# Attention score tiles re-laid out block-major with the fully masked block skipped, and the softmax pipeline lag shortened by one step

A Trainium2 kernel in Tile, reviewed for correctness before it was run.

## The reference

~~~python
import numpy as np
import jax
import jax.numpy as jnp
def _softmax(x, axis=-1):
    return jax.nn.softmax(x, axis=axis)
def _gelu(x):
    return jax.nn.gelu(x, approximate=True)
def _silu(x):
    return jax.nn.silu(x)
def _sigmoid(x):
    return jax.nn.sigmoid(x)
def _layernorm(x, axis=-1, eps=1e-05):
    m = jnp.mean(x, axis=axis, keepdims=True)
    v = jnp.var(x, axis=axis, keepdims=True)
    return (x - m) / jnp.sqrt(v + eps)
def _scatter_add(tgt, idx, src, axis=0):
    return tgt.at[idx].add(src)
def _segment_sum(src, seg, n):
    return jax.ops.segment_sum(src, seg, n)
kernel_name = 'mk_prb_d2_jaxref_r4_923ec0'
def setup_inputs(seed: int=0):
    np.random.seed(seed)
    _w = jnp.asarray
    def _L0_attn_setup():
        import jax, jax.numpy as jnp
        import numpy as np
        B, T, D, H = (2, 512, 512, 16)
        DH = D // H
        ROPE_BASE = 10000.0
        def _rope(x, cos, sin):
            x0 = x[..., 0::2]
            x1 = x[..., 1::2]
            r0 = cos * x0 - sin * x1
            r1 = sin * x0 + cos * x1
            return jnp.stack((r0, r1), axis=-1).reshape(x.shape)
        key = jax.random.key(seed)
        ks = jax.random.split(key, 5)
        s = D ** (-0.5)
        return {'X': jax.random.normal(ks[0], (B, T, D), dtype=jnp.float32), 'Wq': jax.random.normal(ks[1], (D, D), dtype=jnp.float32) * s, 'Wk': jax.random.normal(ks[2], (D, D), dtype=jnp.float32) * s, 'Wv': jax.random.normal(ks[3], (D, D), dtype=jnp.float32) * s, 'Wo': jax.random.normal(ks[4], (D, D), dtype=jnp.float32) * s}
    _L0_attn_in = _L0_attn_setup()
    def _L0_ffn_setup():
        import jax, jax.numpy as jnp
        import numpy as np
        DIM_IN = 512
        DIM_HIDDEN = 2048
        key = jax.random.key(seed)
        k_x, k_g, k_u, k_d = jax.random.split(key, 4)
        s_in = 1.0 / np.sqrt(DIM_IN)
        s_hid = 1.0 / np.sqrt(DIM_HIDDEN)
        x = jax.random.normal(k_x, (4, 512, DIM_IN), dtype=jnp.float32)
        w_gate = jax.random.uniform(k_g, (DIM_HIDDEN, DIM_IN), jnp.float32, -s_in, s_in)
        w_up = jax.random.uniform(k_u, (DIM_HIDDEN, DIM_IN), jnp.float32, -s_in, s_in)
        w_down = jax.random.uniform(k_d, (DIM_IN, DIM_HIDDEN), jnp.float32, -s_hid, s_hid)
        return {'x': x, 'w_gate': w_gate, 'w_up': w_up, 'w_down': w_down}
    _L0_ffn_in = _L0_ffn_setup()
    def _L1_attn_setup():
        import jax, jax.numpy as jnp
        import numpy as np
        D_MODEL = 512
        N_HEADS = 16
        HEAD_DIM = D_MODEL // N_HEADS
        BATCH = 2
        SEQ = 512
        def apply_rope(x):
            b, h, t, d = x.shape
            half = d // 2
            pos = jnp.arange(t, dtype=x.dtype)[:, None]
            inv_freq = 1.0 / 10000.0 ** (jnp.arange(half, dtype=x.dtype) / half)
            angles = pos * inv_freq[None, :]
            sin = jnp.sin(angles)[None, None]
            cos = jnp.cos(angles)[None, None]
            x1, x2 = (x[..., :half], x[..., half:])
            return jnp.concatenate([x1 * cos - x2 * sin, x1 * sin + x2 * cos], axis=-1)
        key = jax.random.key(seed)
        ks = jax.random.split(key, 5)
        scale = 1.0 / np.sqrt(D_MODEL)
        x = jax.random.normal(ks[0], (BATCH, SEQ, D_MODEL), dtype=jnp.float32)
        Wq = jax.random.normal(ks[1], (D_MODEL, D_MODEL), dtype=jnp.float32) * scale
        Wk = jax.random.normal(ks[2], (D_MODEL, D_MODEL), dtype=jnp.float32) * scale
        Wv = jax.random.normal(ks[3], (D_MODEL, D_MODEL), dtype=jnp.float32) * scale
        Wo = jax.random.normal(ks[4], (D_MODEL, D_MODEL), dtype=jnp.float32) * scale
        return {'x': x, 'Wq': Wq, 'Wk': Wk, 'Wv': Wv, 'Wo': Wo}
    _L1_attn_in = _L1_attn_setup()
    def _L1_ffn_setup():
        import jax, jax.numpy as jnp
        import numpy as np
        HIDDEN = 512
        INTER = 1408
        B, S = (2, 512)
        def _ternary(key, shape):
            return jax.random.randint(key, shape, -1, 2).astype(jnp.float32)
        key = jax.random.key(seed)
        ks = jax.random.split(key, 7)
        x = jax.random.normal(ks[0], (B, S, HIDDEN), dtype=jnp.float32)
        gate_w = _ternary(ks[1], (INTER, HIDDEN))
        up_w = _ternary(ks[2], (INTER, HIDDEN))
        down_w = _ternary(ks[3], (HIDDEN, INTER))
        gate_s = jax.random.uniform(ks[4], (INTER,), minval=0.01, maxval=0.1, dtype=jnp.float32)
        up_s = jax.random.uniform(ks[5], (INTER,), minval=0.01, maxval=0.1, dtype=jnp.float32)
        down_s = jax.random.uniform(ks[6], (HIDDEN,), minval=0.01, maxval=0.1, dtype=jnp.float32)
        return {'x': x, 'gate_w': gate_w, 'up_w': up_w, 'down_w': down_w, 'gate_s': gate_s, 'up_s': up_s, 'down_s': down_s}
    _L1_ffn_in = _L1_ffn_setup()
    _d = {'L0_attn_X': _L0_attn_in['X'], 'L0_attn_Wq': _L0_attn_in['Wq'], 'L0_attn_Wk': _L0_attn_in['Wk'], 'L0_attn_Wv': _L0_attn_in['Wv'], 'L0_attn_Wo': _L0_attn_in['Wo'], 'L0_ffn_w_gate': _L0_ffn_in['w_gate'], 'L0_ffn_w_up': _L0_ffn_in['w_up'], 'L0_ffn_w_down': _L0_ffn_in['w_down'], 'L1_attn_Wq': _L1_attn_in['Wq'], 'L1_attn_Wk': _L1_attn_in['Wk'], 'L1_attn_Wv': _L1_attn_in['Wv'], 'L1_attn_Wo': _L1_attn_in['Wo'], 'L1_ffn_gate_w': _L1_ffn_in['gate_w'], 'L1_ffn_up_w': _L1_ffn_in['up_w'], 'L1_ffn_down_w': _L1_ffn_in['down_w'], 'L1_ffn_gate_s': _L1_ffn_in['gate_s'], 'L1_ffn_up_s': _L1_ffn_in['up_s'], 'L1_ffn_down_s': _L1_ffn_in['down_s']}
    _x0 = _d['L0_attn_X']
    _d['L0_attn_X'] = jax.random.normal(jax.random.fold_in(jax.random.key(seed), 1), (2, 1024, 512), dtype=_x0.dtype)
    del _x0
    return _d
def reference(L0_attn_X, L0_attn_Wq, L0_attn_Wk, L0_attn_Wv, L0_attn_Wo, L0_ffn_w_gate, L0_ffn_w_up, L0_ffn_w_down, L1_attn_Wq, L1_attn_Wk, L1_attn_Wv, L1_attn_Wo, L1_ffn_gate_w, L1_ffn_up_w, L1_ffn_down_w, L1_ffn_gate_s, L1_ffn_up_s, L1_ffn_down_s):
    def _L0_attn_ref(X, Wq, Wk, Wv, Wo):
        import jax, jax.numpy as jnp
        import numpy as np
        B, T, D, H = (2, 512, 512, 16)
        DH = D // H
        ROPE_BASE = 10000.0
        def _rope(x, cos, sin):
            x0 = x[..., 0::2]
            x1 = x[..., 1::2]
            r0 = cos * x0 - sin * x1
            r1 = sin * x0 + cos * x1
            return jnp.stack((r0, r1), axis=-1).reshape(x.shape)
        b, t, d = X.shape
        Q = X @ Wq.T
        K = X @ Wk.T
        V = X @ Wv.T
        Qh = Q.reshape(b, t, H, DH).transpose(0, 2, 1, 3)
        Kh = K.reshape(b, t, H, DH).transpose(0, 2, 1, 3)
        Vh = V.reshape(b, t, H, DH).transpose(0, 2, 1, 3)
        theta = ROPE_BASE ** (-2.0 * jnp.arange(DH // 2, dtype=jnp.float32) / DH)
        angles = jnp.arange(t, dtype=jnp.float32)[:, None] * theta[None, :]
        cos = jnp.cos(angles).astype(X.dtype)
        sin = jnp.sin(angles).astype(X.dtype)
        Qr = _rope(Qh, cos, sin)
        Kr = _rope(Kh, cos, sin)
        scores = jnp.einsum('bhqd,bhkd->bhqk', Qr, Kr) * DH ** (-0.5)
        causal = jnp.triu(jnp.ones((t, t), dtype=bool), 1)
        scores = jnp.where(causal, jnp.finfo(scores.dtype).min, scores)
        pattern = jax.nn.softmax(scores, axis=-1)
        heads = jnp.einsum('bhqk,bhkd->bqhd', pattern, Vh).reshape(b, t, d)
        return heads @ Wo.T
    def _L0_ffn_ref(x, w_gate, w_up, w_down):
        import jax, jax.numpy as jnp
        import numpy as np
        DIM_IN = 512
        DIM_HIDDEN = 2048
        gate = jnp.einsum('bsd,hd->bsh', x, w_gate)
        up = jnp.einsum('bsd,hd->bsh', x, w_up)
        gated = jax.nn.silu(gate) * up
        return jnp.einsum('bsh,dh->bsd', gated, w_down)
    def _L1_attn_ref(x, Wq, Wk, Wv, Wo):
        import jax, jax.numpy as jnp
        import numpy as np
        D_MODEL = 512
        N_HEADS = 16
        HEAD_DIM = D_MODEL // N_HEADS
        BATCH = 2
        SEQ = 512
        def apply_rope(x):
            b, h, t, d = x.shape
            half = d // 2
            pos = jnp.arange(t, dtype=x.dtype)[:, None]
            inv_freq = 1.0 / 10000.0 ** (jnp.arange(half, dtype=x.dtype) / half)
            angles = pos * inv_freq[None, :]
            sin = jnp.sin(angles)[None, None]
            cos = jnp.cos(angles)[None, None]
            x1, x2 = (x[..., :half], x[..., half:])
            return jnp.concatenate([x1 * cos - x2 * sin, x1 * sin + x2 * cos], axis=-1)
        b, t, _ = x.shape
        def proj(W):
            y = jnp.einsum('btd,ed->bte', x, W)
            return y.reshape(b, t, N_HEADS, HEAD_DIM).transpose(0, 2, 1, 3)
        q = apply_rope(proj(Wq))
        k = apply_rope(proj(Wk))
        v = proj(Wv)
        scores = jnp.einsum('bhqd,bhkd->bhqk', q, k) / np.sqrt(HEAD_DIM)
        causal = jnp.tril(jnp.ones((t, t), dtype=bool))
        scores = jnp.where(causal[None, None], scores, -jnp.inf)
        attn = jax.nn.softmax(scores, axis=-1)
        out = jnp.einsum('bhqk,bhkd->bhqd', attn, v)
        out = out.transpose(0, 2, 1, 3).reshape(b, t, D_MODEL)
        return jnp.einsum('btd,ed->bte', out, Wo)
    def _L1_ffn_ref(x, gate_w, up_w, down_w, gate_s, up_s, down_s):
        import jax, jax.numpy as jnp
        import numpy as np
        HIDDEN = 512
        INTER = 1408
        B, S = (2, 512)
        def _ternary(key, shape):
            return jax.random.randint(key, shape, -1, 2).astype(jnp.float32)
        b, s, h = x.shape
        xf = x.reshape(b * s, h)
        g = jnp.einsum('th,ih->ti', xf, gate_w) * gate_s
        u = jnp.einsum('th,ih->ti', xf, up_w) * up_s
        hdn = jax.nn.silu(g) * u
        out = jnp.einsum('ti,hi->th', hdn, down_w) * down_s
        return out.reshape(b, s, -1)
    x = L0_attn_X
    xn = _layernorm(x, axis=-1)
    x = x + _L0_attn_ref(xn, L0_attn_Wq, L0_attn_Wk, L0_attn_Wv, L0_attn_Wo) + _L0_ffn_ref(xn, L0_ffn_w_gate, L0_ffn_w_up, L0_ffn_w_down)
    xn = _layernorm(x, axis=-1)
    x = x + _L1_attn_ref(xn, L1_attn_Wq, L1_attn_Wk, L1_attn_Wv, L1_attn_Wo) + _L1_ffn_ref(xn, L1_ffn_gate_w, L1_ffn_up_w, L1_ffn_down_w, L1_ffn_gate_s, L1_ffn_up_s, L1_ffn_down_s)
    return x
_drawn_inputs = setup_inputs
def setup_inputs(seed=0):
    import zlib
    import numpy as np
    out = dict(_drawn_inputs(seed))
    spreads = {}
    factors = {}
    for name, (base, spread) in spreads.items():
        noise = np.random.default_rng([zlib.crc32(name.encode()), seed]).standard_normal(out[name].shape)
        drawn = base * np.exp(spread * noise) if base else spread * noise
        out[name] = jnp.asarray(drawn.astype(out[name].dtype))
    for name, factor in factors.items():
        out[name] = (out[name] * factor).astype(out[name].dtype)
    return out
~~~

## The kernel before

This version passed the check below.

~~~python
from contextlib import ExitStack
import numpy as np
import concourse.bass as bass
import concourse.tile as tile
from concourse import mybir
from concourse.bass import ts
from concourse.masks import make_identity
from concourse._compat import with_exitstack
F32 = mybir.dt.float32
AF = mybir.ActivationFunctionType
ALU = mybir.AluOpType
AX = mybir.AxisListType
PSUM = bass.MemoryType.PSUM
DRAM = bass.MemoryType.DRAM
P = 128
B, T, D, H = 2, 1024, 512, 16
DH = D // H
NT = B * T
TB = 512
QC = T // P
DC = D // P
HG = P // DH
NG = H // HG
QB = 256
NQB = T // QB
SQ = 32
NSQ = QB // SQ
EPS = 1e-5
SCALE = DH ** -0.5
MASKED = -(2.0 ** 100)
HIDDEN = (2048 // P, 1408 // P)
SLICE = 4
LAG = 6
SWAP = ([d ^ 1 for d in range(DH)], [(d + DH // 2) % DH for d in range(DH)])
@with_exitstack
def two_layers(ctx: ExitStack, tc: tile.TileContext, x_in, attn_w, ffn_w, ffn_s, rope, out):
    nc = tc.nc
    ctx.enter_context(tc.manual_schedule())
    def pool(name, bufs, space=None):
        return ctx.enter_context(tc.tile_pool(name=name, bufs=bufs, **({"space": space} if space else {})))
    const = pool("const", 1)
    xp = pool("xp", 1)
    wqk_p = pool("wqk", 1)
    wv_p = pool("wv", 1)
    wo_p = pool("wo", 2)
    tab_p = pool("tab", 1)
    wgu_p = pool("wgu", 2)
    wd_p = pool("wd", SLICE)
    hp = pool("hp", 2 * SLICE)
    qk_p = pool("qk", 2)
    op = pool("op", 2)
    tp = pool("tp", 2 * (LAG + 1))
    acc_p = pool("acc", 2)
    mb_p = pool("mb", 2)
    tmp = pool("tmp", 2)
    small = pool("small", 2)
    dram = pool("dram", 4, DRAM)
    xd = pool("xd", 1, DRAM)
    p_st = pool("p_st", 2, PSUM)
    p_av = pool("p_av", 1, PSUM)
    p_m = pool("p_m", 3, PSUM)
    ident = const.tile([P, P], F32, tag="ident", name="ident")
    make_identity(nc, ident)
    eps = const.tile([P, 1], F32, tag="eps", name="eps")
    nc.gpsimd.memset(eps, EPS)
    ones = const.tile([P, DH], F32, tag="ones", name="ones")
    nc.gpsimd.memset(ones, 1.0)
    gate_s, up_s, down_s = ffn_s
    gs = const.tile([P, gate_s.shape[1]], F32, tag="gs", name="gs")
    us = const.tile([P, up_s.shape[1]], F32, tag="us", name="us")
    ds_ = const.tile([P, D], F32, tag="ds", name="ds")
    phases = [(layer, b) for layer in range(2) for b in range(B)]
    x_mid = [xd.tile([P, D], F32, tag=f"xm{t}", name=f"xm{t}") for t in range(NT // P)]
    x, xnT, oT, qkT, v, tables = {}, {}, {}, {}, {}, {}
    def source(ph, t):
        layer, b = phases[ph]
        return x_in[ts(b * QC + t, P), :] if layer == 0 else x_mid[b * QC + t]
    stats, raw_x = {}, {}
    def load_raw(ph, t):
        if ph == 0:
            raw_x[ph, t] = x[ph, t]
            return
        raw_x[ph, t] = tmp.tile([P, D], F32, tag="xs", name=f"xr{ph}_{t}")
        nc.sync.dma_start(out=raw_x[ph, t], in_=source(ph, t))
    def ln_stats(ph, t):
        tb, q = divmod(t, 4)
        if q == 0:
            stats[ph, tb] = small.tile([P, 4, 2], F32, tag="mv", name=f"mv{ph}_{tb}")
        st = small.tile([P, 6], F32, tag="st", name=f"st{ph}_{t}")
        nc.vector.bn_stats(st, raw_x.pop((ph, t)))
        nc.vector.bn_aggr(stats[ph, tb][:, q, :], st)
        if q == 3:
            rstd = small.tile([P, 4], F32, tag="rstd", name=f"rstd{ph}_{tb}")
            nc.scalar.activation(rstd, stats[ph, tb][:, :, 1], AF.Sqrt, bias=eps)
            nc.vector.reciprocal(rstd, rstd)
            stats[ph, tb] = (stats[ph, tb], rstd)
    normed = {}
    def ln_scale(ph, t):
        tb, q = divmod(t, 4)
        mv, rstd = stats[ph, tb]
        s = raw_x.pop((ph, t))
        n = tmp.tile([P, D], F32, tag="xs", name=f"xn{t}") if ph == 0 else s
        nc.vector.tensor_scalar(n, s, mv[:, q, 0:1], rstd[:, q : q + 1], ALU.subtract, ALU.mult)
        normed[ph, t] = n
    def ln_transpose(ph, t):
        tb, q = divmod(t, 4)
        if q == 0:
            xnT[ph, tb] = xp.tile([P, DC, TB], F32, tag=f"xnT{tb}", name=f"xnT{ph}_{tb}")
        s = normed.pop((ph, t))
        tr = p_m.tile([P, DC, P], F32, tag="m", name=f"tr{ph}_{t}")
        for c in range(DC):
            nc.tensor.transpose(tr[:, c, :], s[:, ts(c, P)], ident)
        nc.scalar.copy(xnT[ph, tb][:, :, ts(q, P)], tr)
    def load_wqk(ph, g, which):
        layer, _ = phases[ph]
        w = wqk_p.tile([P, DC, P], F32, tag=f"w{which}", name=f"w{which}{ph}_{g}")
        src = attn_w[layer]["qk".index(which)]
        nc.sync.dma_start(out=w, in_=src[:, ts(g, P)].rearrange("(c p) e -> p c e", p=P))
        wqk[ph, g, which] = w
    wqk = {}
    def project_qk(ph, g, which, half):
        layer, b = phases[ph]
        name = f"{which}{ph}_{g}"
        if half == 0:
            qkT[ph, g, which] = (wqk[ph, g, which], qk_p.tile([P, T], F32, tag=which, name=f"{name}T"))
        w, dst = qkT[ph, g, which]
        cos, sin = tables[ph]
        ps = p_m.tile([P, TB], F32, tag="m", name=f"ps_{name}_{half}")
        for c in range(DC):
            nc.tensor.matmul(ps, w[:, c, :], xnT[ph, half][:, c, :], start=(c == 0), stop=(c == DC - 1))
        if half == 1 and (ph, g) != (len(phases) - 1, NG - 1):
            load_wqk(*((ph, g + 1) if g + 1 < NG else (ph + 1, 0)), which)
        raw = tmp.tile([P, TB], F32, tag="raw", name=f"raw_{name}_{half}")
        swapped = tmp.tile([P, TB], F32, tag="swapped", name=f"sw_{name}_{half}")
        nc.scalar.activation(raw, ps, AF.Copy, scale=SCALE if which == "q" else 1.0)
        nc.vector.stream_shuffle(swapped, raw, SWAP[layer])
        cols = ts(half, TB)
        nc.gpsimd.tensor_tensor(raw, raw, cos[:, cols], ALU.mult)
        nc.vector.tensor_tensor(swapped, swapped, sin[:, cols], ALU.mult)
        nc.gpsimd.tensor_tensor(dst[:, cols], raw, swapped, ALU.add)
        if (g, which, half) == (NG - 1, "q", 1) and ph + 1 < len(phases):
            load_tables(ph + 1)
    def load_tables(ph):
        layer, b = phases[ph]
        if b > 0:
            tables[ph] = tables[ph - 1]
            return
        ts_ = []
        for n, name in enumerate(("cos", "sin")):
            t = tab_p.tile([P, T], F32, tag=name, name=f"{name}{layer}")
            nc.sync.dma_start(out=t, in_=rope[layer, n])
            ts_.append(t)
        tables[ph] = ts_
    wv = {}
    def load_wv(ph):
        layer, _ = phases[ph]
        wv[ph] = wv_p.tile([P, DC, D], F32, tag="wv", name=f"wv{ph}")
        nc.sync.dma_start(out=wv[ph], in_=attn_w[layer][2].rearrange("(c p) e -> p c e", p=P))
    def project_v(ph, t):
        ps = p_m.tile([P, D], F32, tag="m", name=f"ps_v{ph}_{t}")
        for c in range(DC):
            nc.tensor.matmul(
                ps, xnT[ph, t // 4][:, c, ts(t % 4, P)], wv[ph][:, c, :], start=(c == 0), stop=(c == DC - 1)
            )
        v[ph, t] = xp.tile([P, D], F32, tag=f"v{t}", name=f"v{ph}_{t}")
        nc.scalar.copy(v[ph, t], ps)
        if t == QC - 1 and ph + 1 < len(phases):
            load_wv(ph + 1)
    parts = {}
    def load_x(ph, t):
        layer, b = phases[ph]
        x[ph, t] = xp.tile([P, D], F32, tag=f"x{t}", name=f"x{ph}_{t}")
        nc.sync.dma_start(out=x[ph, t], in_=source(ph, t))
        parts[ph, t] = -(-HIDDEN[layer] // SLICE) + NG
    def onto_x(ph, t, ps):
        layer, b = phases[ph]
        xt = x[ph, t]
        nc.vector.tensor_tensor(xt, ps, xt, ALU.add)
        parts[ph, t] -= 1
        if parts[ph, t] == 0:
            row = b * QC + t
            nc.sync.dma_start(out=x_mid[row] if layer == 0 else out[ts(row, P), :], in_=xt)
            if ph + 1 < len(phases):
                fill.at(now[0] + 1, 0.0, lambda: load_x(ph + 1, t))
    wo = {}
    def load_wo(ph, g):
        layer, _ = phases[ph]
        wo[ph, g] = wo_p.tile([P, D], F32, tag="wo", name=f"wo{ph}_{g}")
        nc.sync.dma_start(out=wo[ph, g], in_=attn_w[layer][3][ts(g, P), :])
    def output(ph, g, t):
        ps = p_m.tile([P, D], F32, tag="m", name=f"ps_o{ph}_{g}_{t}")
        nc.tensor.matmul(ps, oT[ph, g][:, ts(t, P)], wo[ph, g], start=True, stop=True)
        if t == 0 and (ph, g) != (len(phases) - 1, NG - 1):
            load_wo(*((ph, g + 1) if g + 1 < NG else (ph + 1, 0)))
        onto_x(ph, t, ps)
    hT, wd, wgu = {}, {}, {}
    hidden_order = [(ph, k) for ph, (layer, _) in enumerate(phases) for k in range(HIDDEN[layer])]
    def load_gu(ph, k):
        layer, _ = phases[ph]
        for name, src in zip("gu", ffn_w[layer]):
            w = wgu_p.tile([P, DC, P], F32, tag=f"w{name}", name=f"w{name}{ph}_{k}")
            nc.sync.dma_start(out=w, in_=src[:, ts(k, P)].rearrange("(c p) h -> p c h", p=P))
            wgu[ph, k, name] = w
    def hidden(ph, k, tb):
        layer, b = phases[ph]
        ps = {}
        def product(name):
            ps[name] = p_m.tile([P, TB], F32, tag="m", name=f"{name}{ph}_{k}_{tb}")
            for c in range(DC):
                nc.tensor.matmul(
                    ps[name], wgu[ph, k, name][:, c, :], xnT[ph, tb][:, c, :], start=(c == 0), stop=(c == DC - 1)
                )
        def gate():
            n = hidden_order.index((ph, k)) + 1
            if tb == 0:
                if 1 < n < len(hidden_order):
                    load_gu(*hidden_order[n])
                wd[ph, k] = wd_p.tile([P, D], F32, tag="wd", name=f"wd{ph}_{k}")
                nc.sync.dma_start(out=wd[ph, k], in_=ffn_w[layer][2][ts(k, P), :])
            product("g")
            h = hT[ph, k, tb] = hp.tile([P, TB], F32, tag="hT", name=f"hT{ph}_{k}_{tb}")
            nc.scalar.activation(h, ps["g"], AF.Silu, scale=1.0 if layer == 0 else gs[:, k : k + 1])
        def up():
            if tb == 1 and layer == 1:
                nc.gpsimd.tensor_tensor(wd[ph, k], wd[ph, k], ds_, ALU.mult)
            product("u")
            h = hT[ph, k, tb]
            if layer == 0:
                nc.vector.tensor_tensor(h, ps["u"], h, ALU.mult)
            else:
                nc.vector.scalar_tensor_tensor(h, ps["u"], us[:, k : k + 1], h, ALU.mult, ALU.mult)
        return gate, up
    def down(ph, ks, t):
        ps = p_m.tile([P, D], F32, tag="m", name=f"d{ph}_{ks[0]}_{t}")
        for k in ks:
            nc.tensor.matmul(
                ps, hT[ph, k, t // 4][:, ts(t % 4, P)], wd[ph, k], start=(k == ks[0]), stop=(k == ks[-1])
            )
        onto_x(ph, t, ps)
    class Run:
        def __init__(self, ph, g, qb):
            self.ph, self.g, self.qb = ph, g, qb
            self.name = f"{ph}_{g}_{qb}"
            self.steps = qb + 1
            self.s, self.acc = {}, [None, None]
        def scores(self, n):
            qT, kT = qkT[self.ph, self.g, "q"][1], qkT[self.ph, self.g, "k"][1]
            last = n == self.steps - 1
            st = [p_st.tile([P, 2, 4, P], F32, tag="st", name=f"sc{self.name}_{n}_{h2}") for h2 in range(2)]
            for k in range(2):
                off = 1 if last and k == 1 else 0
                for j in range(HG):
                    rows = slice(j * DH, (j + 1) * DH)
                    nc.tensor.matmul(
                        st[j // 2][:, j % 2, 2 * k + off : 2 * k + 2, :],
                        kT[rows, ts(2 * n + k, P)],
                        qT[rows, self.qb * QB + off * P : (self.qb + 1) * QB],
                        start=True,
                        stop=True,
                    )
            if n == 0:
                self.rmax = small.tile([P, NQB, 2, 2, 2, NSQ], F32, tag="rmax", name=f"rmax{self.name}")
            for h2 in range(2):
                s = self.s[n, h2] = tp.tile([P, 2, 4, P], F32, tag="s", name=f"s{self.name}_{n}_{h2}")
                if last:
                    nc.scalar.copy(s[:, :, 0:2, :], st[h2][:, :, 0:2, :])
                    nc.scalar.copy(s[:, :, 3, :], st[h2][:, :, 3, :])
                else:
                    nc.scalar.copy(s, st[h2])
        def mask(self, n):
            for h2 in range(2):
                s = self.s[n, h2]
                nc.gpsimd.memset(s[:, :, 2, :], MASKED)
                for blk in (0, 3):
                    d = s[:, :, blk, :]
                    nc.gpsimd.affine_select(
                        out=d,
                        in_=d,
                        compare_op=ALU.is_ge,
                        fill=MASKED,
                        base=0,
                        pattern=[[0, 2], [1, P]],
                        channel_multiplier=-1,
                    )
        def blocks(self, n, h2):
            nc.vector.tensor_reduce(
                self.rmax[:, n, h2].rearrange("p j k b -> p (j k b)"),
                self.s[n, h2].rearrange("p j b q -> p (j b q)").rearrange("p (b s) -> p b s", s=SQ),
                AX.X,
                ALU.max,
                apply_transpose=True,
            )
            if (n, h2) == (self.steps - 1, 1):
                self.m1 = small.tile([P, 2, 2, NSQ], F32, tag="m1", name=f"m1_{self.name}")
                two = small.tile([P, NQB, 4, NSQ], F32, tag="two", name=f"two{self.name}")
                flat = self.rmax.rearrange("p n h j k b -> p n (h j) k b")
                nc.vector.tensor_tensor(
                    two[:, : self.steps], flat[:, : self.steps, :, 0, :], flat[:, : self.steps, :, 1, :], ALU.max
                )
                nc.vector.tensor_reduce(
                    self.m1.rearrange("p h j b -> p (h j b)"),
                    two[:, : self.steps].rearrange("p n h b -> p (h b) n"),
                    AX.X,
                    ALU.max,
                )
        def maxima(self):
            tr = p_m.tile([HG * NSQ, P], F32, tag="m", name=f"mtr{self.name}")
            nc.tensor.transpose(tr, self.m1.rearrange("p h j b -> p (h j b)"), ident)
            m2 = small.tile([HG * NSQ, SQ], F32, tag="m2", name=f"m2_{self.name}")
            nc.vector.tensor_reduce(m2, tr.rearrange("c (a p) -> c p a", p=SQ), AX.X, ALU.max)
            md = dram.tile([HG * NSQ, SQ], F32, tag="md", name=f"md{self.name}")
            nc.sync.dma_start(out=md, in_=m2)
            self.mb = mb_p.tile([P, HG, QB], F32, tag="mb", name=f"mb{self.name}")
            nc.sync.dma_start(
                out=self.mb.rearrange("p j q -> p (j q)"),
                in_=md.rearrange("c s -> (c s)").partition_broadcast(P),
            )
        def exps(self, n):
            for h2 in range(2):
                s = self.s[n, h2].rearrange("p j (k b) q -> p j k (b q)", k=2)
                m = self.mb[:, 2 * h2 : 2 * h2 + 2, :].unsqueeze(2).to_broadcast([P, 2, 2, QB])
                nc.vector.tensor_tensor(s, s, m, ALU.subtract)
                nc.scalar.activation(s, s, AF.Exp)
        def summed(self, n, h2):
            e = self.s[n, h2].rearrange("p j (k b) q -> p k j (b q)", k=2)
            if n == 0:
                self.acc[h2] = acc_p.tile([P, 2, QB], F32, tag=f"acc{h2}", name=f"acc{self.name}_{h2}")
                nc.gpsimd.tensor_tensor(self.acc[h2], e[:, 0], e[:, 1], ALU.add)
                return
            for k in range(2):
                nc.gpsimd.tensor_tensor(self.acc[h2], self.acc[h2], e[:, k], ALU.add)
        def weighted(self, n):
            if n == 0:
                self.av = p_av.tile([P, 2, QB], F32, tag="av", name=f"av{self.name}")
            last = n == self.steps - 1
            for k in range(2):
                off = 1 if last and k == 1 else 0
                for j in range(HG):
                    head = self.g * HG + j
                    nc.tensor.matmul(
                        self.av[j * DH : (j + 1) * DH, 0, off * P :],
                        v[self.ph, 2 * n + k][:, ts(head, DH)],
                        self.s[n, j // 2][:, j % 2, 2 * k + off : 2 * k + 2, :].rearrange("p b q -> p (b q)"),
                        start=(n == 0 and k == 0),
                        stop=(last and k == 1),
                    )
        def total(self):
            for j in range(HG):
                nc.tensor.matmul(
                    self.av[j * DH : (j + 1) * DH, 1, :], ones, self.acc[j // 2][:, j % 2, :], start=True, stop=True
                )
            self.s = self.acc = None
        def normalise(self):
            if self.qb == 0:
                oT[self.ph, self.g] = op.tile([P, T], F32, tag="oT", name=f"oT{self.ph}_{self.g}")
            sT = tmp.tile([P, NSQ, SQ], F32, tag="sT", name=f"sT{self.name}", bufs=1)
            nc.vector.transpose(sT.rearrange("p b s -> p (b s)"), self.av[:, 1, :])
            rec = small.tile([P, NSQ], F32, tag="rec", name=f"rec{self.name}")
            nc.vector.reciprocal(rec, sT[:, :, 0])
            rT = tmp.tile([P, NSQ, SQ], F32, tag="rT", name=f"rT{self.name}", bufs=1)
            nc.vector.transpose(rT, rec.unsqueeze(2).to_broadcast([P, NSQ, SQ]))
            nc.vector.tensor_tensor(
                oT[self.ph, self.g][:, ts(self.qb, QB)],
                self.av[:, 0, :],
                rT.rearrange("p b s -> p (b s)"),
                ALU.mult,
            )
    runs = [Run(ph, g, qb) for ph in range(len(phases)) for g in range(NG) for qb in range(NQB)]
    steps = [(r, n) for r in runs for n in range(r.steps)]
    per_group = NQB * (NQB + 1) // 2
    per_phase = NG * per_group
    done_at = [LAG + 1 + sum(range(1, t // 2 + 2)) for t in range(QC)]
    now = [0]
    class Fill:
        def __init__(self):
            self.timed, self.rest = [], []
        def at(self, step, cost, fn):
            self.timed.append((step, cost, fn))
        def add(self, cost, fn, step=0):
            self.rest.append((cost, fn, step))
        def run(self, step, share):
            spent = 0.0
            while True:
                due = next((i for i, item in enumerate(self.timed) if item[0] <= step), None)
                if due is not None:
                    cost, fn = self.timed[due][1:]
                elif self.rest and self.rest[0][2] <= step:
                    cost, fn, _ = self.rest[0]
                else:
                    return spent
                if spent + cost / 2 > share:
                    return spent
                if due is not None:
                    self.timed.pop(due)
                else:
                    self.rest.pop(0)
                fn()
                spent += cost
    fill = Fill()
    PROJ = 4.0
    marks = [0]
    def queue_phase(ph):
        layer, b = phases[ph]
        t0 = ph * per_phase
        nxt = ph + 1 if ph + 1 < len(phases) else None
        for g in range(NG):
            if g + 1 < NG:
                for n, (half, w) in enumerate((half, w) for half in range(2) for w in "kq"):
                    fill.at(t0 + g * per_group + 1 + n, PROJ, lambda g=g, w=w, half=half: project_qk(ph, g + 1, w, half))
            for t in range(QC):
                fill.at(t0 + g * per_group + done_at[t], 1.0, lambda g=g, t=t: output(ph, g, t))
        for t in range(QC):
            fill.at(t0 + (3 + t // 2 if ph else 0), PROJ, lambda t=t: project_v(ph, t))
        if nxt:
            for t in range(QC):
                fill.at(t0 + per_phase - 22 + t, 0.0, lambda t=t: load_raw(nxt, t))
                fill.at(t0 + per_phase - 21 + t, 0.0, lambda t=t: ln_stats(nxt, t))
        n = HIDDEN[layer]
        slices = [list(range(k0, min(n, k0 + SLICE))) for k0 in range(0, n, SLICE)]
        for ks in slices:
            parts_ = [part for k in ks for tb in range(2) for part in hidden(ph, k, tb)]
            if (ph, ks[0]) in started:
                parts_ = parts_[started[ph, ks[0]] :]
            work = [(PROJ, fn) for fn in parts_]
            downs = [
                (float(len(ks)), lambda ks=ks, t=t: down(ph, ks, t), t0 - per_phase + 3 * per_group + done_at[t])
                for t in range(QC)
            ]
            if ks is not slices[-1] or nxt is None:
                for item in work + downs:
                    fill.add(*item)
                continue
            for item in work[:-2]:
                fill.add(*item)
            late = work[-2:] + downs
            def raw(t):
                if t < QC:
                    load_raw(nxt, t)
            def scale(t):
                if t < QC:
                    ln_scale(nxt, t)
            fill.add(0.0, lambda: (raw(0), raw(1), scale(0)))
            for t in range(QC):
                def one(t=t):
                    scale(t + 1)
                    ln_transpose(nxt, t)
                    raw(t + 2)
                if t != 4:
                    fill.add(*late.pop(0))
                fill.add(0.7, one)
            for half in range(2):
                for w in "kq":
                    fill.add(PROJ, lambda w=w, half=half: project_qk(nxt, 0, w, half))
            fill.add(0.0, lambda: marks.append(nxt))
            for item in late:
                fill.add(*item)
    def left(ph):
        n = sum(c for s, c, _ in fill.timed if s < (ph + 1) * per_phase)
        for c, _, _ in fill.rest:
            n += c
        return n - (0.0 if ph + 1 == len(phases) or ph + 1 in marks else 8.0)
    started = {(0, 0): 2}
    for t in range(4):
        load_x(0, t)
    for w in "kq":
        load_wqk(0, 0, w)
    for t in range(4, QC):
        load_x(0, t)
    load_gu(0, 0)
    load_tables(0)
    load_wv(0)
    load_gu(0, 1)
    load_wo(0, 0)
    nc.sync.dma_start(out=gs, in_=gate_s)
    nc.sync.dma_start(out=us, in_=up_s)
    nc.sync.dma_start(out=ds_, in_=down_s.partition_broadcast(P))
    first = hidden(0, 0, 0)
    def first_stats(tb):
        for t in range(4 * tb, 4 * tb + 4):
            load_raw(0, t)
            ln_stats(0, t)
    first_stats(0)
    for tb in range(2):
        for t in range(4 * tb, 4 * tb + 4):
            load_raw(0, t)
            ln_scale(0, t)
            ln_transpose(0, t)
        if tb == 0:
            first_stats(1)
        for w in "kq":
            project_qk(0, 0, w, tb)
        if tb == 0:
            for part in first:
                part()
    total = len(steps)
    ended = None
    for i in range(total + LAG):
        ph = min(i // per_phase, len(phases) - 1)
        now[0] = i
        if i % per_phase == 0 and i < total:
            while ph not in marks:
                fill.run(i - 1, 1.0)
            queue_phase(ph)
        run, n = steps[i] if i < total else (None, 0)
        if run:
            run.scores(n)
        if ended:
            ended.normalise()
            ended = None
        if 0 < i <= total and steps[i - 1][1] == steps[i - 1][0].steps - 1:
            steps[i - 1][0].maxima()
        old, m = steps[i - LAG] if i >= LAG else (None, 0)
        if run and n == run.steps - 1:
            run.mask(n)
        if 0 <= i - LAG + 1 < total:
            r, k = steps[i - LAG + 1]
            r.exps(k)
            for h2 in range(2):
                r.summed(k, h2)
        end = total + LAG if ph == len(phases) - 1 else (ph + 1) * per_phase
        share = left(ph) / (end - i)
        spent = fill.run(i, 0.3 * share)
        if run:
            run.blocks(n, 0)
        spent += fill.run(i, 0.6 * share - spent)
        if run:
            run.blocks(n, 1)
        fill.run(i, share - spent)
        if old:
            old.weighted(m)
            if m == old.steps - 1:
                old.total()
                ended = old
    ended.normalise()
    now[0] = total + LAG
    while fill.timed or fill.rest:
        fill.run(10**6, 1e3)
def rope_tables():
    pos = np.arange(T, dtype=np.float32)
    half = np.arange(DH // 2, dtype=np.float32)
    base = np.float32(10000.0)
    freq0 = np.power(base, np.float32(-2.0) * half / np.float32(DH))
    freq1 = np.float32(1.0) / np.power(base, half / np.float32(DH // 2))
    d = np.arange(P) % DH
    tables = []
    for freq, pair, first in ((freq0, d // 2, d % 2 == 0), (freq1, d % (DH // 2), d < DH // 2)):
        angles = (freq[pair][:, None] * pos[None, :]).astype(np.float32)
        sign = np.where(first, -1.0, 1.0).astype(np.float32)[:, None]
        tables.append(np.stack([np.cos(angles), np.sin(angles) * sign]))
    return np.ascontiguousarray(np.stack(tables), dtype=np.float32)
def kernel(**inputs):
    import concourse.bacc as bacc
    from concourse.bass_utils import run_bass_kernel_spmd
    a = {k: np.asarray(v) for k, v in inputs.items()}
    arrays = {"x": a["L0_attn_X"].reshape(NT, D), "rope": rope_tables()}
    for layer in range(2):
        for w in "qkvo":
            arrays[f"w{w}{layer}"] = a[f"L{layer}_attn_W{w}"].T
    for layer, form in enumerate(("L0_ffn_w_{}", "L1_ffn_{}_w")):
        for w in ("gate", "up", "down"):
            arrays[f"{w}{layer}"] = a[form.format(w)].T
    for w in ("gate", "up"):
        arrays[f"{w}_s"] = a[f"L1_ffn_{w}_s"].reshape(-1, P).T
    arrays["down_s"] = a["L1_ffn_down_s"]
    arrays = {f"in_{k}": np.ascontiguousarray(v) for k, v in arrays.items()}
    nc = bacc.Bacc("TRN2", target_bir_lowering=False, num_devices=1, dynamic_dma_scratch_size=1024)
    given = {
        k[3:]: nc.dram_tensor(k, v.shape, mybir.dt.from_np(v.dtype), kind="ExternalInput").ap()
        for k, v in arrays.items()
    }
    out = nc.dram_tensor("out", (NT, D), F32, kind="ExternalOutput").ap()
    with tile.TileContext(nc) as tc:
        two_layers(
            tc,
            given["x"],
            [[given[f"w{w}{layer}"] for w in "qkvo"] for layer in range(2)],
            [[given[f"{w}{layer}"] for w in ("gate", "up", "down")] for layer in range(2)],
            [given["gate_s"], given["up_s"], given["down_s"]],
            given["rope"],
            out,
        )
    r = run_bass_kernel_spmd(nc, [arrays], core_ids=[0])
    return r.results[0]["out"].reshape(B, T, D)
~~~

## The change

The score tile becomes [query/key block, head, query], and the key chunks are swapped, so the three live blocks of a diagonal step are contiguous. The block that causality removes entirely is then neither copied, masked, reduced, exponentiated nor summed, and one `affine_select` per head pair covers both diagonal blocks. The running maxima, the broadcast maximum tile and the denominator accumulators follow the new layout, and the pairwise max folds into a single reduction. `LAG` drops to 5, with exponentials and weighted values in the same iteration, which saves two score tiles.

~~~diff
--- before.py
+++ after.py
@@ -29,9 +29,9 @@
 SCALE = DH ** -0.5
 MASKED = -(2.0 ** 100)
 HIDDEN = (2048 // P, 1408 // P)
 SLICE = 4
-LAG = 6
+LAG = 5
 SWAP = ([d ^ 1 for d in range(DH)], [(d + DH // 2) % DH for d in range(DH)])
 @with_exitstack
 def two_layers(ctx: ExitStack, tc: tile.TileContext, x_in, attn_w, ffn_w, ffn_s, rope, out):
     nc = tc.nc
@@ -246,109 +246,122 @@
         def scores(self, n):
             qT, kT = qkT[self.ph, self.g, "q"][1], qkT[self.ph, self.g, "k"][1]
             last = n == self.steps - 1
             st = [p_st.tile([P, 2, 4, P], F32, tag="st", name=f"sc{self.name}_{n}_{h2}") for h2 in range(2)]
-            for k in range(2):
-                off = 1 if last and k == 1 else 0
+            for k in (1, 0):
+                off = 1 if last and k == 0 else 0
                 for j in range(HG):
                     rows = slice(j * DH, (j + 1) * DH)
                     nc.tensor.matmul(
                         st[j // 2][:, j % 2, 2 * k + off : 2 * k + 2, :],
-                        kT[rows, ts(2 * n + k, P)],
+                        kT[rows, ts(2 * n + 1 - k, P)],
                         qT[rows, self.qb * QB + off * P : (self.qb + 1) * QB],
                         start=True,
                         stop=True,
                     )
             if n == 0:
-                self.rmax = small.tile([P, NQB, 2, 2, 2, NSQ], F32, tag="rmax", name=f"rmax{self.name}")
+                self.rmax = small.tile([P, 2, NQB, 4, NSQ], F32, tag="rmax", name=f"rmax{self.name}")
             for h2 in range(2):
-                s = self.s[n, h2] = tp.tile([P, 2, 4, P], F32, tag="s", name=f"s{self.name}_{n}_{h2}")
-                if last:
-                    nc.scalar.copy(s[:, :, 0:2, :], st[h2][:, :, 0:2, :])
-                    nc.scalar.copy(s[:, :, 3, :], st[h2][:, :, 3, :])
-                else:
-                    nc.scalar.copy(s, st[h2])
+                s = self.s[n, h2] = tp.tile([P, 4, 2, P], F32, tag="s", name=f"s{self.name}_{n}_{h2}")
+                a = 1 if last else 0
+                nc.scalar.copy(s[:, a:], st[h2].rearrange("p j b q -> p b j q")[:, a:])
         def mask(self, n):
             for h2 in range(2):
-                s = self.s[n, h2]
-                nc.gpsimd.memset(s[:, :, 2, :], MASKED)
-                for blk in (0, 3):
-                    d = s[:, :, blk, :]
-                    nc.gpsimd.affine_select(
-                        out=d,
-                        in_=d,
-                        compare_op=ALU.is_ge,
-                        fill=MASKED,
-                        base=0,
-                        pattern=[[0, 2], [1, P]],
-                        channel_multiplier=-1,
-                    )
+                d = self.s[n, h2][:, 1:3].rearrange("p b j q -> p (b j) q")
+                nc.gpsimd.affine_select(
+                    out=d,
+                    in_=d,
+                    compare_op=ALU.is_ge,
+                    fill=MASKED,
+                    base=0,
+                    pattern=[[0, 4], [1, P]],
+                    channel_multiplier=-1,
+                )
+            nc.gpsimd.memset(self.rmax[:, :, n, 0, :], MASKED)
         def blocks(self, n, h2):
+            a = 1 if n == self.steps - 1 else 0
             nc.vector.tensor_reduce(
-                self.rmax[:, n, h2].rearrange("p j k b -> p (j k b)"),
-                self.s[n, h2].rearrange("p j b q -> p (j b q)").rearrange("p (b s) -> p b s", s=SQ),
+                self.rmax[:, h2, n, a:].rearrange("p k b -> p (k b)"),
+                self.s[n, h2][:, a:].rearrange("p k j q -> p (k j q)").rearrange("p (b s) -> p b s", s=SQ),
                 AX.X,
                 ALU.max,
                 apply_transpose=True,
             )
             if (n, h2) == (self.steps - 1, 1):
-                self.m1 = small.tile([P, 2, 2, NSQ], F32, tag="m1", name=f"m1_{self.name}")
-                two = small.tile([P, NQB, 4, NSQ], F32, tag="two", name=f"two{self.name}")
-                flat = self.rmax.rearrange("p n h j k b -> p n (h j) k b")
-                nc.vector.tensor_tensor(
-                    two[:, : self.steps], flat[:, : self.steps, :, 0, :], flat[:, : self.steps, :, 1, :], ALU.max
-                )
+                self.m1 = small.tile([P, 2, 2 * NSQ], F32, tag="m1", name=f"m1_{self.name}")
                 nc.vector.tensor_reduce(
-                    self.m1.rearrange("p h j b -> p (h j b)"),
-                    two[:, : self.steps].rearrange("p n h b -> p (h b) n"),
+                    self.m1,
+                    self.rmax[:, :, : self.steps].rearrange("p h n (k q) b -> p h (q b) (n k)", k=2),
                     AX.X,
                     ALU.max,
                 )
         def maxima(self):
             tr = p_m.tile([HG * NSQ, P], F32, tag="m", name=f"mtr{self.name}")
-            nc.tensor.transpose(tr, self.m1.rearrange("p h j b -> p (h j b)"), ident)
+            nc.tensor.transpose(tr, self.m1.rearrange("p h b -> p (h b)"), ident)
             m2 = small.tile([HG * NSQ, SQ], F32, tag="m2", name=f"m2_{self.name}")
             nc.vector.tensor_reduce(m2, tr.rearrange("c (a p) -> c p a", p=SQ), AX.X, ALU.max)
             md = dram.tile([HG * NSQ, SQ], F32, tag="md", name=f"md{self.name}")
             nc.sync.dma_start(out=md, in_=m2)
-            self.mb = mb_p.tile([P, HG, QB], F32, tag="mb", name=f"mb{self.name}")
+            self.mb = mb_p.tile([P, 2, 2, 2 * P], F32, tag="mb", name=f"mb{self.name}")
             nc.sync.dma_start(
-                out=self.mb.rearrange("p j q -> p (j q)"),
+                out=self.mb.rearrange("p h b q -> p (h b q)"),
                 in_=md.rearrange("c s -> (c s)").partition_broadcast(P),
             )
         def exps(self, n):
             for h2 in range(2):
-                s = self.s[n, h2].rearrange("p j (k b) q -> p j k (b q)", k=2)
-                m = self.mb[:, 2 * h2 : 2 * h2 + 2, :].unsqueeze(2).to_broadcast([P, 2, 2, QB])
-                nc.vector.tensor_tensor(s, s, m, ALU.subtract)
-                nc.scalar.activation(s, s, AF.Exp)
+                s = self.s[n, h2].rearrange("p (k b) j q -> p k b (j q)", k=2)
+                m = self.mb[:, h2]
+                if n == self.steps - 1:
+                    nc.vector.tensor_tensor(s[:, 0, 1], s[:, 0, 1], m[:, 1], ALU.subtract)
+                    nc.vector.tensor_tensor(s[:, 1], s[:, 1], m, ALU.subtract)
+                    e = self.s[n, h2][:, 1:]
+                else:
+                    m = m.rearrange("p b q -> p (b q)").unsqueeze(1).to_broadcast([P, 2, 4 * P])
+                    s = s.rearrange("p k b q -> p k (b q)")
+                    nc.vector.tensor_tensor(s, s, m, ALU.subtract)
+                    e = self.s[n, h2]
+                nc.scalar.activation(e, e, AF.Exp)
         def summed(self, n, h2):
-            e = self.s[n, h2].rearrange("p j (k b) q -> p k j (b q)", k=2)
+            e = self.s[n, h2].rearrange("p (k b) j q -> p k b (j q)", k=2)
+            last = n == self.steps - 1
             if n == 0:
-                self.acc[h2] = acc_p.tile([P, 2, QB], F32, tag=f"acc{h2}", name=f"acc{self.name}_{h2}")
-                nc.gpsimd.tensor_tensor(self.acc[h2], e[:, 0], e[:, 1], ALU.add)
+                self.acc[h2] = acc_p.tile([P, 2, 2 * P], F32, tag=f"acc{h2}", name=f"acc{self.name}_{h2}")
+            acc = self.acc[h2]
+            if n == 0 and last:
+                nc.gpsimd.tensor_copy(acc[:, 0], e[:, 1, 0])
+                nc.gpsimd.tensor_tensor(acc[:, 1], e[:, 0, 1], e[:, 1, 1], ALU.add)
                 return
-            for k in range(2):
-                nc.gpsimd.tensor_tensor(self.acc[h2], self.acc[h2], e[:, k], ALU.add)
+            if n == 0:
+                nc.gpsimd.tensor_tensor(acc, e[:, 0], e[:, 1], ALU.add)
+                return
+            nc.gpsimd.tensor_tensor(acc, acc, e[:, 1], ALU.add)
+            if last:
+                nc.gpsimd.tensor_tensor(acc[:, 1], acc[:, 1], e[:, 0, 1], ALU.add)
+            else:
+                nc.gpsimd.tensor_tensor(acc, acc, e[:, 0], ALU.add)
         def weighted(self, n):
             if n == 0:
                 self.av = p_av.tile([P, 2, QB], F32, tag="av", name=f"av{self.name}")
             last = n == self.steps - 1
-            for k in range(2):
-                off = 1 if last and k == 1 else 0
+            for k in (1, 0):
+                off = 1 if last and k == 0 else 0
                 for j in range(HG):
                     head = self.g * HG + j
                     nc.tensor.matmul(
                         self.av[j * DH : (j + 1) * DH, 0, off * P :],
-                        v[self.ph, 2 * n + k][:, ts(head, DH)],
-                        self.s[n, j // 2][:, j % 2, 2 * k + off : 2 * k + 2, :].rearrange("p b q -> p (b q)"),
-                        start=(n == 0 and k == 0),
-                        stop=(last and k == 1),
+                        v[self.ph, 2 * n + 1 - k][:, ts(head, DH)],
+                        self.s[n, j // 2][:, 2 * k + off : 2 * k + 2, j % 2, :],
+                        start=(n == 0 and k == 1),
+                        stop=(last and k == 0),
                     )
         def total(self):
             for j in range(HG):
                 nc.tensor.matmul(
-                    self.av[j * DH : (j + 1) * DH, 1, :], ones, self.acc[j // 2][:, j % 2, :], start=True, stop=True
+                    self.av[j * DH : (j + 1) * DH, 1, :],
+                    ones,
+                    self.acc[j // 2].rearrange("p b (j q) -> p b j q", j=2)[:, :, j % 2, :],
+                    start=True,
+                    stop=True,
                 )
             self.s = self.acc = None
         def normalise(self):
             if self.qb == 0:
@@ -511,13 +524,12 @@
             steps[i - 1][0].maxima()
         old, m = steps[i - LAG] if i >= LAG else (None, 0)
         if run and n == run.steps - 1:
             run.mask(n)
-        if 0 <= i - LAG + 1 < total:
-            r, k = steps[i - LAG + 1]
-            r.exps(k)
+        if old:
+            old.exps(m)
             for h2 in range(2):
-                r.summed(k, h2)
+                old.summed(m, h2)
         end = total + LAG if ph == len(phases) - 1 else (ph + 1) * per_phase
         share = left(ph) / (end - i)
         spent = fill.run(i, 0.3 * share)
         if run:
~~~

## The check

The check is the build for the chip, then a run in the instruction-level simulator with its race detector on. The run must end, and the outputs must be finite and agree with the reference within bounds. The ways it can end:

A. it passes
B. a data race: two accesses to the same memory (SBUF, PSUM or DRAM) that nothing orders, a PSUM bank conflict among them
C. a semaphore race: a wait that different increments can meet, or an increment or clear that is not ordered with a wait and can change what the wait sees
D. deadlock or hang: instructions wait on each other for ever, whether the build finds the cycle, the simulator stops, or the run times out
E. NaN or inf turns up in an output or on the way
F. wrong values: finite, but they differ from the reference by more than the check allows
G. a read of memory that was never written or still holds another tile's data, or an access out of bounds
H. the build refuses the kernel: no space, an operand or instruction that the hardware rules do not allow, or a check of the builder such as low-precision accumulation
I. the chip stops the program with an error

## The review, before the run

**Unwritten block 0.** On the last step, `k=0` holds key 2n+1 and `off=1`, so the matmuls fill blocks 1, 2 and 3.
- The copy uses `[:, a:]` with `a=1`, and `mask` takes `[:, 1:3]`, the two diagonals.
- `blocks` starts at `a`. `exps` touches `s[:, 0, 1]`, `s[:, 1]` and `[:, 1:]`.
- `summed` reads `e[:, 1]` and `e[:, 0, 1]`. `weighted` with `k=0` takes `1:2`.
- Nothing reads block 0 of `s` or `st`.

**rmax.** The reduction leaves `rmax[:, h2, n, 0]` unwritten on the last step. `nc.gpsimd.memset(self.rmax[:, :, n, 0, :], MASKED)` fills it for both h2, and it is emitted before the `blocks` call that reads it. Earlier steps write all four blocks.

**Layout of maxima.** 768/32 = 24 outputs match `[3, 8]`.
- `(q b)` merges at stride 1. `(n k)` merges because 32 = 2·16, also with one step.
- `m1` columns are (h, block, head, sub-block), so flattened `md` is (h, b, j, q), which is `mb`'s shape.
- A 24-block `apply_transpose` reduction is new; each 32×32 block stays whole.

**PSUM.** The first `weighted` matmul is now `k=1`, which covers all 256 columns with `start=(n == 0 and k == 1)`. `k=0` then accumulates, on half the columns if last. The Trainium skill's PSUM page says a starting matmul clears bits over its bank and quadrants but not data. The two starting score matmuls per bank therefore remain harmless in reversed order. Bank count stays 4+1+3 = 8.

**Shapes.** The moving operand in `weighted` and `total` is now [P, 2, 128] against a [32, 256] output. The old scores matmul already paired a 3-D output with a 2-D operand, so matching element counts should suffice. The PSUM copy needs three free dimensions on ScalarE, as the old broadcast subtraction did on VectorE.

**s slots.** There are 2·(5+1) = 12. Step i reuses step i−6, whose last reader `weighted` is in iteration i−1.

**mb slots (2).** Exponentials still run at step+5, as before (6−1). A four-step run starting at a gets its maxima at a+4 and its first use at a+5.
- In each group the qb=1 tile is allocated at offset 3, while the previous qb=3 tile is read until offset 4. That DMA holds the sync queue for one iteration.
- A load behind it, consumed by VectorE in the same iteration, would be a deadlock.
- The layer-norm reload burst is such a pattern. It begins about 52–60 cost units before phase end, at 10–13 per step, near iteration 35, past offset 33.
- The `load_raw` at 22 still runs in iteration 22 even with two outputs now due there (2+4 spent of about 10).

**av, acc, oT.** `total` runs at e+5. `normalise` runs at e+6, before the next `weighted`. `done_at` uses `LAG`, so outputs fall one step after normalisation.

**v.** It has one slot per chunk.
- Old readers finish at t0+1+n and the rewrite is due at t0+3+n, so slack grows.
- First use moves up to t0+5. In the tightest phase (385/45 ≈ 8.6 per step) chunk 0 is projected at step 3 and chunk 1 at step 4, and the fill also precedes `weighted`.

**x.** `load_x` queues behind the v projections and clears by about step 8. The first output needing t=4 is due at 12. The t=0..3 tiles load by step 0 and are needed from 7.

**Numerics.** The same causal set is summed, and a block formerly contributing exp(−2^100)=0 is simply omitted. Any consistent per-query shift cancels.

Least trusted: the two-slot `mb` stall combined with the shifted fill schedule, then the 3-D moving operand.

A 87%, B 1%, C 1%, D 3%, E 1%, F 2%, G 1%, H 4%, I 0%.
Forecast: A.

## The result

The version passed the check. It also gave the right result on a Trainium2 chip.

## Which parts matter

Each of these was run through the same check:

- the change without its part at lines 256 to 288 (from `kT[rows, ts(2 * n + k, P)],`) of the kernel before: was refused by the build ("ValueError: Input dims and shape must have the same length. input_dims = [["p"], ["h"], ["n"], ["k", "q"], ["b"]], input_shape = [128, 4, 1, 2, 2, 8] /   line 589, in kernel: two_layers( /   line 543, in two_layers: run.blocks(n, 1)")
- the change without its part at lines 336 to 345 (from `for k in range(2):`) of the kernel before: was refused by the build ("IndexError: slice (Some(3), Some(4), None) for dimension 2 is out of range [0, 2] for [128, 4, 2, 128] /   line 585, in kernel: two_layers( /   line 542, in two_layers: old.weighted(m)")
- the change without its part at lines 350 to 519 (from `self.av[j * DH : (j + 1) * DH, 1, :], ones, self.acc[j // 2][:, j % 2,`) of the kernel before: gave wrong values ("output 0 (2, 1024, 512): relative error 2.741e-01 (under 2e-2 is asked for); farthest at (1, 128, 219): -12.100615501403809 for 2.468294143676758")

## Why

The change passes because one new index order is carried through every producer and consumer of a score tile, and under the shorter lag no tile's wait for a slot closes a cycle.

**The skipped block.** Block index is `2 * k + b`, and `k=0` now means key chunk 2n+1. On the last step, block 0 is entirely above the diagonal, blocks 1 and 2 are the two diagonals, and block 3 is fully live.
- Matmuls, copy, mask, reduction, exponential and sums all start at block 1, through `off`, `a`, `[:, 1:3]`, `s[:, 0, 1]` and `e[:, 0, 1]`.
- The one table whose block 0 entry is still read is `rmax`. `nc.gpsimd.memset(self.rmax[:, :, n, 0, :], MASKED)` fills the missing entry before the reduction into `m1`, and MASKED is never a query's final maximum because every query keeps its diagonal score.
- Without that line the reduction would read bytes this run never wrote (not run).

**The maxima.** Each block holds 2 heads × 128 queries, which is 8 sub-blocks of 32. The pattern `"p h n (k q) b -> p h (q b) (n k)"` leaves columns in the order (head pair, query block, head, sub-block), which is the order of `mb`. The run with the old `rmax` shape against this pattern was refused: the slice of the tile was `[128, 4, 1, 2, 2, 8]` and the pattern names five dimensions.

**The head index.** `weighted` now puts the block slice before `j % 2`. The old order was refused because slice 3 to 4 falls on a dimension of size 2.

`total` is a silent place. `self.acc[j // 2][:, j % 2, :]` still has 256 columns, so it builds, but `j % 2` then selects a query block instead of a head.
- An even head would divide queries 128 to 255 of each 256-query run by its neighbour's sums for queries 0 to 127.
- The run of the change without its part at lines 350 to 519 gave relative error 2.741e-01, farthest at query 128. By this reading, query 128 in an even head is divided by the neighbour's sum for query 0, which has a single key.
- That run also restored the earlier `exps` call. By the code, this call still follows `maxima` in its iteration and should not change values. The two were not run apart.

**Accumulation.** `k=1` comes first and covers all 256 columns with `start=(n == 0 and k == 1)`. `k=0` then adds. On a chip, keeping the start on `k == 0` in the reversed order would leave the first matmul to add or overwrite as the bits left in the bank decide, and the second would overwrite what the first had put in the columns they share (not run).

**Slots.** `tp` has 2·(5+1) = 12, two per step, so step i takes the slots of step i−6. The last reader of those, `weighted`, is in iteration i−1.
- With 10 slots, the copy in `scores(i)` would need slots held until `weighted` of step i−5.
- In code order that copy comes first, then the `Exp` of step i−5 on the same engine, then `weighted`.
- The copy would wait for `weighted`, which waits for the `Exp` queued behind the copy: a deadlock if that order is kept (not run).

**mb.** Two slots, with exponentials still five steps after the scores. A four-step run starting at a has `maxima` at a+4 and first use at a+5. The qb=1 load at group offset 3 waits for the previous qb=3 tile, which is read until offset 4. Before the change the spacing was the same, 6−1.

**Not settled.** The runs do not show how close the sync queue comes to a cycle behind that waiting load, nor how much the skipped block saves.

## On a chip

The version also gave the right result on a Trainium2 chip, so the two agree for this input; nothing shown says how many runs were made. The Trainium skill's PSUM page says that PSUM's written-bits persist from earlier kernels and that a wrong accumulation start raises no error. Here, by the code, each accumulation begins with a starting matmul, and no other start falls in its bank and quadrants before its last matmul.

## The review in hindsight

The forecast was right. The deciding step was the trace of block 0 through every reader, together with the finding that `rmax` is the one place where a skipped entry is still read and that the `memset` fills it. The slot count for `s` and the layout of the maxima were worked out with numbers and hold.

There is one real gap. For `total` the review checks only the shape: "The moving operand in `weighted` and `total` is now [P, 2, 128] against a [32, 256] output." It does not say that `j % 2` must pick a head out of a tile now ordered (block, head, query). The run with the old `total`, which also had the earlier `exps` call, points to this as a place where a slip builds and yields wrong values, since old and new slices both have 256 columns. Writing out the columns of `acc` as (b, j, q) would have closed it.

The legality of the 3-D moving operand was argued from an older matmul with the 3-D side on the output ("should suffice"). The argument was by analogy, and the build bore it out. The `mb` stall, named together with the shifted fill schedule as least trusted, has the same spacing as before the change, as the review itself notes; only the surrounding fill schedule moved.

## What to carry to other kernels

When a tile's axes are reordered, follow each consumer by the meaning of its columns as well as its shape. Of the three runs with a part left out, two were refused by the build, while the one whose old slice had the same column count ran and gave wrong values. When a block is skipped, list every reader of every table derived from it. After reversing an accumulation loop, check that the start flag sits on the matmul now issued first; by the Trainium skill's PSUM page, a mistake there shows up as wrong results, not as an error.
